# A change to a kernel

A Trainium2 kernel in Tile. Each change is traced through the code before it is run; then its result is given, and at the end why.

## The inputs

From the reference program:

~~~python
kernel_name = 'mk_flamingo_gated_d2_seqx_r4_77c49c'
~~~

The reference program's inputs, by name, type and shape:

~~~text
x: float32 [4, 512, 512]
ctx_2048: float32 [4, 512, 512]
mask_BxS2_bf1: bool [4, 512]
g_xattn: float32 [2]
g_ffn: float32 [2]
L0_ffn_w1: float32 [2048, 512]
L0_ffn_w2: float32 [512, 2048]
L1_xattn_Wq: float32 [512, 512]
L1_xattn_Wk: float32 [512, 128]
L1_xattn_Wv: float32 [512, 128]
L1_xattn_Wo: float32 [512, 512]
L1_ffn_router_w: float32 [8, 512]
L1_ffn_gate_w: float32 [8, 512, 352]
L1_ffn_up_w: float32 [8, 512, 352]
L1_ffn_down_w: float32 [8, 352, 512]
L1_ffn_s_gate_w: float32 [512, 704]
L1_ffn_s_gate_b: float32 [704]
L1_ffn_s_up_w: float32 [512, 704]
L1_ffn_s_up_b: float32 [704]
L1_ffn_s_down_w: float32 [704, 512]
L1_ffn_s_down_b: float32 [512]
~~~

## The kernel

This version passes the check below. Parts that the changes do not touch are left out, as marked.

~~~python
import math
from contextlib import ExitStack, nullcontext
import concourse.bass as bass
import concourse.tile as tile
from concourse import mybir
from concourse._compat import with_exitstack
from concourse.bass_types import dram_disjoint_views
from concourse.masks import make_identity
F32 = mybir.dt.float32
BF16 = mybir.dt.bfloat16
I32 = mybir.dt.int32
I16 = mybir.dt.int16
U8 = mybir.dt.uint8
AF = mybir.ActivationFunctionType
ALU = mybir.AluOpType
AX = mybir.AxisListType
PSUM = bass.MemoryType.PSUM
P = 128
B, S, D = 4, 512, 512
NT = B * S // P
TB = S // P
DC = D // P
INNER = 4 * D
IC = INNER // P
NH, NG, DH = 16, 4, 32
HPG = NH // NG
E, I = 8, 352
ICH = ((0, 128), (128, 128), (256, 96))
MT = 2 * B * S // P + E - 1
RW = D + 2
WR = 2 * DC * I + len(ICH) * D
SH = (3 * P, 2 * P + P // 2)
SWR = tuple(2 * DC * n + 3 * D for n in SH)
LN_EPS = 1e-5
FP8_MAX = 448.0
BIG = 1e30
# ... lines 37 to 59 left out
):
    nc = tc.nc
    const = ctx.enter_context(tc.tile_pool(name="const", bufs=1))
    small = ctx.enter_context(tc.tile_pool(name="small", bufs=4))
    ps_big = ctx.enter_context(tc.tile_pool(name="ps_big", bufs=3, space=PSUM))
    ps_acc = ctx.enter_context(tc.tile_pool(name="ps_acc", bufs=2, space=PSUM))
    def big(name):
        return ps_big.tile([P, 2, 512], F32, tag="big", name=name)
    def acc(name):
        return ps_acc.tile([P, 512], F32, tag="acc", name=name)
    ident = const.tile([P, P], F32, name="ident")
    make_identity(nc, ident)
    ones = const.tile([P, P], F32, name="ones")
    nc.gpsimd.memset(ones, 1.0)
    mhalf = const.tile([P, 4], F32, name="mhalf")
    nc.gpsimd.memset(mhalf, -0.5)
    x_sb = const.tile([P, NT, D], F32, name="x_sb")
    x_t = x.rearrange("(t p) d -> p t d", p=P)
    out_t = out[: B * S, :].rearrange("(t p) d -> p t d", p=P)
    gates = const.tile([P, 4], F32, name="gates")
    tg = const.tile([P, 4], F32, name="tg")
    moew = ctx.enter_context(tc.tile_pool(name="moew", bufs=1))
    def place(k, name, dtype=F32):
        n = SWR[0] if k == 0 else WR
        return moew.tile([P, n if dtype == F32 else 2 * n], dtype, tag=f"place_{k}", name=name)
# ... lines 85 to 87 left out
    mk = const.tile([P, B, TB], F32, name="mk")
    mbias = const.tile([P, B, TB], F32, name="mbias")
    def layer_norm_stats(b, tag, add=nc.vector):
        t0 = b * TB
        mv = small.tile([P, TB, 2], F32, tag="mv", name=f"mv_{tag}_{t0}")
        for i in range(TB):
            st = small.tile([P, 6], F32, tag="st", name=f"st_{tag}_{t0 + i}")
            nc.vector.bn_stats(st, x_sb[:, t0 + i, :])
            nc.vector.bn_aggr(mv[:, i, :], st)
        ve = small.tile([P, TB], F32, tag="ve", name=f"ve_{tag}_{t0}")
        add.tensor_scalar_add(ve, mv[:, :, 1], LN_EPS)
        rstd = small.tile([P, TB], F32, tag="rstd", name=f"rstd_{tag}_{t0}")
        nc.gpsimd.tensor_tensor(rstd, ve, mhalf, ALU.pow)
        return mv, rstd
    def layer_norm(dst, t, i, mv, rstd):
        nc.vector.tensor_scalar(
            dst, x_sb[:, t, :], mv[:, i, 0:1], rstd[:, i : i + 1], ALU.subtract, ALU.mult
        )
    def fp8_round(y, e):
        nc.vector.tensor_scalar(
            e.bitcast(I32), y.bitcast(I32), 0x7F800000, None, ALU.bitwise_and
        )
        nc.vector.tensor_scalar(e, e, 2.0**-6, 1.5 * 2.0**20, ALU.max, ALU.mult)
        nc.vector.tensor_tensor(y, y, e, ALU.add)
        nc.vector.tensor_tensor(y, y, e, ALU.subtract)
    def split3(dst, src, rest):
        nc.scalar.copy(dst[:, 0, :], src)
        nc.vector.tensor_tensor(rest, src, dst[:, 0, :], ALU.subtract)
        nc.scalar.copy(dst[:, 1, :], rest)
        nc.vector.tensor_tensor(dst[:, 2, :], rest, dst[:, 1, :], ALU.subtract)
    row_tables = place(1, "row_tables", BF16)
# ... lines 119 to 123 left out
    def tables(pool):
        place_i = pool.tile([P, 1], I32, name="place_i")
        nc.gpsimd.iota(place_i, [[0, 1]], base=0, channel_multiplier=1)
        nc.vector.tensor_single_scalar(place_i, place_i, 31, ALU.bitwise_and)
        place = pool.tile([P, 1], F32, name="place")
        nc.vector.tensor_copy(place, place_i)
        base = pool.tile([P, 1], F32, name="base")
        for i in range(HPG):
            nc.gpsimd.memset(base[32 * i : 32 * i + 32, :], 2.0 ** (-0.5 * (i + 1)))
        def col(name):
            return pool.tile([P, 1], F32, name=name)
        part = [col(f"part_{r}") for r in range(3)]
# ... lines 136 to 148 left out
        wide = pool.tile([P, S], BF16, name="wide")
# ... lines 150 to 156 left out
        ali = pool.tile([P, S], F32, name="ali")
# ... lines 158 to 161 left out
        ali3 = pool.tile([P, 3, S], BF16, name="ali3")
        ali_rest = pool.tile([P, S], F32, name="ali_rest")
# ... lines 164 to 172 left out
        mrow8 = pool.tile([B, S], U8, name="mrow8")
        nc.sync.dma_start(out=mrow8, in_=mask_row.rearrange("o b s -> (o b) s"))
        mrow = pool.tile([B, S], BF16, name="mrow")
# ... lines 176 to 182 left out
    state = {"pend": None}
    groups = [(b, g) for b in range(B) for g in range(NG)]
    WHOLE, LOW, HIGH = slice(0, S), slice(0, S // 2), slice(S // 2, S)
    def product(*args, **how):
        tc.keep_in_program_order(nc.tensor.matmul(*args, **how))
    def keys(b, g):
        k4 = qk.tile([P, S], F32, tag="k4", name=f"k4_{b}_{g}", bufs=5)
        for i in range(HPG):
            fetch = nc.sync.dma_start(
                out=k4[32 * i : 32 * i + 32, :], in_=kT[32 * g : 32 * g + 32, b, :]
            )
        state["fetch"] = fetch.ins
        state["k4", b, g] = k4
    def row_stats_c(b):
        state["c", b] = layer_norm_stats(b, "c", nc.gpsimd)
        state["xnT", b] = one.tile([P, DC, S], F32, tag="xnT", name=f"xnT_{b}", bufs=2)
    def row_turn(b, i, tp, copy=nc.scalar.copy):
        t = b * TB + i
        v = npool.tile([P, D], F32, tag="v", name=f"vc_{t}")
        layer_norm(v, t, i, *state["c", b])
        for dc in range(DC):
            tc.keep_in_program_order(
                nc.tensor.transpose(
                    tp[:, dc * P : (dc + 1) * P], v[:, dc * P : (dc + 1) * P], ident
                )
            )
        xT = state["xnT", b][:, :, i * P : (i + 1) * P]
        return lambda: copy(xT, tp.rearrange("p (c q) -> p c q", q=P))
    def queries(b, g, dc, cols=WHOLE):
# ... lines 212 to 222 left out
        if last:
            qT = qk.tile([P, S], F32, tag="qT", name=f"qT_{b}_{g}", bufs=4)
# ... lines 225 to 231 left out
    def scores(name, lhs_row, rhs_row, lhs, rhs):
        sc = [big(f"{name}_{j}") for j in range(2)]
        for own, (left, right) in enumerate(((lhs_row, rhs_row), (lhs, rhs))):
            for i in range(HPG):
                product(
                    sc[i // 2][:, i % 2, :],
                    lhsT=left(i),
                    rhs=right(i),
                    start=own == 0,
                    stop=own == 1,
                )
        return sc
    def maxima(b, g, i):
        qT, k4 = state["qT", b, g], state["k4", b, g]
        if i == 0:
            state["nmax", b, g] = npool.tile([P, TB, HPG], F32, tag="nmax", name=f"nmax_{b}_{g}")
# ... lines 248 to 260 left out
    def split_maxima(b, g):
        nmax = state.pop(("nmax", b, g))
        parts = npool.tile([P, TB, HPG, 3], BF16, tag="parts", name=f"parts_{b}_{g}")
        for k in range(3):
            nc.gpsimd.tensor_copy(parts[:, :, :, k], nmax)
            if k < 2:
                nc.gpsimd.tensor_tensor(nmax, nmax, parts[:, :, :, k], ALU.subtract)
        state["parts", b, g] = parts
    def turn_maxima(b, g, tp):
# ... lines 270 to 278 left out
        def rows():
            neg3 = npool.tile([3 * HPG, S], BF16, tag="neg3", name=f"neg3_{b}_{g}")
            nc.scalar.copy(neg3, tp[: 3 * HPG, :])
            for i in range(HPG):
                nc.sync.dma_start(
                    out=by_query[b % 2][32 * i + 3 + B : 32 * i + 6 + B, g, :],
                    in_=neg3[3 * i : 3 * i + 3, :],
                )
        return rows
    def weigh(b, g, kc, ex):
# ... lines 289 to 299 left out
        if kc == TB - 1:
            if g == 0:
                state["attnT", b] = epool.tile(
# ... lines 303 to 305 left out
    def add_up(b, g, kc, ex):
# ... lines 307 to 311 left out
        else:
            part = epool.tile([P, HPG, S], F32, tag="part", name=f"part_{b}_{g}_{kc}", bufs=2)
# ... lines 314 to 320 left out
    def sums(b, g):
        parts = state.pop(("sum", b, g))
        sm = acc(f"sm_{b}_{g}")
        for k, part in enumerate(parts):
# ... lines 325 to 332 left out
        state["rec", b, g] = epool.tile([P, S], F32, tag="rec", name=f"rec_{b}_{g}", bufs=2)
        nc.scalar.copy(state["rec", b, g], sm)
    def divide(b, g, u):
        at = state["attnT", b][:, g, u * P : (u + 1) * P]
        r = state["rec", b, g][:, u * P : (u + 1) * P]
        tc.keep_in_program_order(nc.vector.reciprocal(r, r))
        nc.gpsimd.tensor_tensor(at, at, r, ALU.mult)
    def weights(b, g, kc):
# ... lines 341 to 349 left out
        ex = epool.tile([P, HPG, S], F32, tag="ex", name=f"ex_{b}_{g}_{kc}", bufs=4)
# ... lines 351 to 363 left out
        o_ps = state["o_ps"]
# ... lines 365 to 376 left out
    def asked(n):
        b, g = groups[n]
        return [(lambda cols=WHOLE, dc=dc: queries(b, g, dc, cols)) for dc in range(DC)]
    def given(t):
        b, i = divmod(t, TB)
        return [(lambda cols=WHOLE, g=g: project(b, i, g, cols)) for g in range(NG)]
    last_n = len(groups) - 1
    ahead, behind = {}, {}
    def stand(where, n, u, f, cols=WHOLE):
        where.setdefault((n, u), []).append(lambda: f(cols))
    def halves(n, u, whole, half):
        stand(ahead, n, u, whole)
        stand(ahead, n, u, half, LOW)
        stand(behind, n, u, half, HIGH)
    def stand_sums(where, n, u, m):
        where.setdefault((n, u), []).append(lambda: sums(*groups[m]))
# ... lines 393 to 464 left out
    with ExitStack() as l0:
        w12 = l0.enter_context(tc.tile_pool(name="w12", bufs=1))
        w1q = place(2, "w1q", BF16)[:, : DC * INNER]
        w2q = w12.tile([P, IC * D], BF16, name="w2q")
        wmean = w12.tile([P, 2], F32, name="wmean")
        with ExitStack() as ph:
            other = ExitStack()
            cpool = other.enter_context(tc.tile_pool(name="cpool", bufs=3, side="right"))
            apool = other.enter_context(tc.tile_pool(name="apool", bufs=2, side="right"))
            wkv = other.enter_context(tc.tile_pool(name="wkv", bufs=1, side="right"))
            bpool = ph.enter_context(tc.tile_pool(name="bpool", bufs=2))
            pin = tc.keep_in_program_order
            def load_batch(b):
                c = cpool.tile([P, DC, S], F32, tag="ctx", name=f"ctx_{b}")
                src = ctxT[b].rearrange("(c p) n -> p c n", p=P)
                for dc in [slice(k, k + 1) for k in range(DC)] if b == 0 else [slice(DC)]:
                    nc.sync.dma_start(out=c[:, dc, :], in_=src[:, dc, :])
                state["ctx", b] = c
            def load_rows(b):
                for ts in [slice(t, t + 1) for t in range(TB)] if b == 0 else [slice(b * TB, b * TB + TB)]:
                    nc.sync.dma_start(out=x_sb[:, ts, :], in_=x_t[:, ts, :])
# ... lines 486 to 490 left out
            wk_sb = wkv.tile([P, DC, NG * DH], F32, name="wk_sb")
            wv_sb = wkv.tile([P, DC, NG * DH], F32, name="wv_sb")
            nc.sync.dma_start(out=wk_sb, in_=wk.rearrange("(c p) n -> p c n", p=P))
            nc.sync.dma_start(out=wv_sb, in_=wv.rearrange("(c p) n -> p c n", p=P))
            def key_mask():
                mk8 = wkv.tile([P, B, TB], U8, name="mk8")
# ... lines 497 to 506 left out
                anyk = wkv.tile([P, B], F32, name="anyk")
# ... lines 508 to 515 left out
            def load_weight(stg, k, src):
                rows = src.shape[0] // (4 * P)
                for c in range(4):
                    w = stg.tile([P, 2048], F32, tag="stage", name=f"stage_{k}_{c}")
                    nc.sync.dma_start(
                        out=w.rearrange("p (a f) -> p a f", a=rows),
                        in_=src[c * rows * P : (c + 1) * rows * P, :].rearrange(
                            "(a p) f -> p a f", p=P
                        ),
                    )
                    state["stage", k, c] = w
                state["sums", k] = small.tile([P, 4], F32, tag="wsum", name=f"wsum_{k}")
            def weight_sum(k, c, dst):
                nc.scalar.activation(
                    dst[:, c * 2048 : (c + 1) * 2048],
                    state["stage", k, c],
                    AF.Abs,
                    accum_out=state["sums", k][:, c : c + 1],
                )
            def weight_mean(k):
                tot = small.tile([P, 1], F32, tag="wtot", name=f"wtot_{k}")
                nc.vector.tensor_reduce(tot, state["sums", k], AX.X, ALU.add)
                tot_ps = acc(f"tot_ps_{k}")
                nc.tensor.matmul(tot_ps[:, 0:1], lhsT=ones, rhs=tot, start=True, stop=True)
                nc.vector.tensor_scalar(
                    wmean[:, k : k + 1], tot_ps[:, 0:1], 1.0 / (INNER * D), 1e-5, ALU.mult, ALU.max
                )
                state["wscale", k] = small.tile([P, 1], F32, tag="wscale", name=f"wscale_{k}")
                nc.vector.reciprocal(state["wscale", k], wmean[:, k : k + 1])
            def weight_round(k, c, dst):
                w = dst[:, c * 2048 : (c + 1) * 2048]
                nc.scalar.mul(w.bitcast(I16), state["stage", k, c], state["wscale", k])
                nc.vector.tensor_scalar(w, w.bitcast(I16), -1.0, 1.0, ALU.max, ALU.min)
            def cross_context(b):
# ... lines 550 to 576 left out
                am = small.tile([P, 16], F32, tag="cam", name=f"cam_{b}", bufs=2)
# ... lines 578 to 583 left out
                peak = small.tile([16, 1], F32, tag="cpeak", name=f"cpeak_{b}", bufs=2)
                nc.vector.tensor_reduce(peak, tp[:16, :P], AX.X, ALU.max)
                wide = small.tile([16, P], F32, tag="cwide", name=f"cwide_{b}", bufs=2)
                nc.vector.tensor_copy(wide, peak.to_broadcast([16, P]))
                nc.tensor.transpose(tp[:, P : P + 16], wide, ident[:16, :16])
                safe = small.tile([P, 16], F32, tag="csafe", name=f"csafe_{b}", bufs=2)
                nc.vector.tensor_scalar_max(safe, tp[:, P : P + 16], 1e-6)
                up = small.tile([P, 16], F32, tag="cup", name=f"cup_{b}", bufs=2)
# ... lines 592 to 595 left out
                for dc in range(DC):
# ... lines 597 to 601 left out
                    e = apool.tile([P, 512], F32, tag="e", name=f"ce_{b}_{dc}")
# ... lines 603 to 606 left out
            def cross_stats(b):
                state["a", b] = layer_norm_stats(b, "a")
            def cross_rows(t):
                v = apool.tile([P, D], F32, tag="v", name=f"va_{t}", bufs=3)
                layer_norm(v, t, t % TB, *state["a", t // TB])
                vb = v.rearrange("p (c q) -> p c q", q=P)
                am = small.tile([P, DC], F32, tag="xam", name=f"xam_{t}")
                nc.vector.tensor_reduce(am, vb, AX.X, ALU.max, apply_absolute_value=True)
                nc.vector.tensor_scalar_max(am, am, 1e-4)
                up = small.tile([P, DC], F32, tag="xup", name=f"xup_{t}")
# ... lines 617 to 623 left out
                e = apool.tile([P, 512], F32, tag="e", name=f"xe_{t}")
# ... lines 625 to 628 left out
            def cross_product(t):
# ... lines 630 to 635 left out
                vT = apool.tile([P, DC, P], F32, tag="vT", name=f"vTa_{t}")
# ... lines 637 to 649 left out
            wout = w12.tile([P, 2], F32, name="wout")
            def scales_left(k):
                o = wout[:, k : k + 1]
                nc.vector.tensor_scalar_mul(o, wmean[:, k : k + 1], 1.0 / 127.0)
                if k == 1:
                    nc.vector.tensor_tensor(o, o, tg[:, 2:3], ALU.mult)
            def norm_scale(ss, n, times, width, tag):
                c = small.tile([P, TB], F32, tag="nc", name=f"nc_{tag}")
                nc.vector.tensor_scalar(
                    c[:, :n], ss, 1e-24 / times, times / width, ALU.max, ALU.mult
                )
                nc.gpsimd.tensor_tensor(c[:, :n], c[:, :n], mhalf[:, :n], ALU.pow)
                return c
            def row_stats(t):
                i = t % TB
                if i == 0:
                    state["mv"] = small.tile([P, TB, 2], F32, tag="mv", name=f"mv_b_{t}")
                mv = state["mv"]
                st = small.tile([P, 6], F32, tag="st", name=f"st_b_{t}")
# ... lines 669 to 672 left out
                ve = small.tile([P, TB], F32, tag="ve", name=f"ve_b_{t}")
                nc.vector.tensor_scalar_add(ve, mv[:, :, 1], LN_EPS)
                rstd = small.tile([P, TB], F32, tag="rstd", name=f"rstd_b_{t}")
                nc.gpsimd.tensor_tensor(rstd, ve, mhalf, ALU.pow)
                state["norm", t // TB] = mv, rstd
            def row_norm(t):
                b, i = divmod(t, TB)
                mv, rstd = state["norm", b]
                if i == 0:
                    state["am", b] = small.tile([P, TB], F32, tag="bam", name=f"bam_{b}")
                v = bpool.tile([P, D], F32, tag="vb", name=f"vb_{t}", bufs=6)
# ... lines 684 to 690 left out
                msq = small.tile([P, TB], F32, tag="msq", name=f"msq_{b}", bufs=2)
# ... lines 692 to 696 left out
                qs = small.tile([P, TB], F32, tag="nqs", name=f"nqs_x{b}", bufs=2)
# ... lines 698 to 700 left out
                state["qs", b] = qs
            def turn(dst, src):
                state["turned"] = nc.sync.dma_start_transpose(out=dst, in_=src).ins
            def to_bf16(q, late=False):
                w = q.bitcast(BF16)
                cut = nc.vector.tensor_scalar(w, q, -128.0, 127.0, ALU.max, ALU.min)
                if late:
                    pin(cut)
                return w
            def row_quant(t):
                b, i = divmod(t, TB)
                xq = bpool.tile([P, D], I16, tag="xq", name=f"xq_{t}")
                pin(nc.scalar.mul(xq, state.pop(("vb", t)), state["qs", b][:, i : i + 1]))
                xqT = bpool.tile([P, DC, P], I16, tag="xqT", name=f"xqT_{t}", bufs=3)
                turn(xqT, xq)
                state["xqT", t] = xqT
            def row_ready(t):
                state["xqT", t] = to_bf16(state["xqT", t])
            def hidden(t):
                xqT, osc = state.pop(("xqT", t)), state["am", t // TB][:, t % TB : t % TB + 1]
                h = state["hpool"].tile([P, INNER], F32, tag="h", name=f"h_{t}")
# ... lines 722 to 743 left out
            def hidden_scales(t):
                h = state["h", t]
                hq = state["hpool"].tile([P, INNER], I16, tag="hq", name=f"hq_{t}")
                hss = small.tile([P, 1], F32, tag="hss", name=f"hss_{t}")
                pin(nc.scalar.activation(hq.bitcast(BF16), h, AF.Square, accum_out=hss))
                ham = small.tile([P, 1], F32, tag="ham", name=f"ham_{t}")
# ... lines 750 to 756 left out
                qs = small.tile([P, 1], F32, tag="hqs", name=f"hqs_{t}")
# ... lines 758 to 761 left out
            def hidden_quant(t):
                h, (hq, qs, osc) = state.pop(("h", t)), state.pop(("hq", t))
                pin(nc.scalar.mul(hq, h, qs))
                hqT = state["hpool"].tile([P, IC, P], I16, tag="hqT", name=f"hqT_{t}")
                turn(hqT, hq)
                state["hqT", t] = hqT, osc
            def down(t):
                hqT, osc = state.pop(("hqT", t))
                hqT = to_bf16(hqT, t >= NT - 2)
                o_ps = acc(f"ob_{t}")
                for c in range(IC):
                    nc.tensor.matmul(
                        o_ps,
                        lhsT=hqT[:, c, :],
                        rhs=w2q[:, c * D : (c + 1) * D],
                        start=c == 0,
                        stop=c == IC - 1,
                    )
                nc.vector.scalar_tensor_tensor(
                    x_sb[:, t, :], o_ps, osc, x_sb[:, t, :], ALU.mult, ALU.add
                )
            def at(t, *what):
                if 0 <= t < NT:
                    for f in what:
                        f(t)
            def go(pieces, n=1):
                for _ in range(n):
                    next(pieces, None)
# ... lines 790 to 815 left out
            with ExitStack() as first:
                stg = first.enter_context(tc.tile_pool(name="stg", bufs=4))
# ... lines 818 to 827 left out
                def w(f, k, *cs):
                    return [lambda c=c: f(k, c, wd[k]) for c in cs]
# ... lines 830 to 843 left out
            hpool = ph.enter_context(tc.tile_pool(name="hpool", bufs=2))
# ... lines 845 to 851 left out
            with tc.tile_pool(name="tmp", bufs=1) as tmp:
                made = tables(tmp)
                def made_here():
                    with tc.issue_after(state["peak"]), tc.issue_after(state["turned"]):
                        go(made)
                        if s == 6:
                            key_mask()
# ... lines 859 to 862 left out
            qk = other.enter_context(tc.tile_pool(name="qk", bufs=2, side="right"))
            npool = other.enter_context(tc.tile_pool(name="npool", bufs=2, side="right"))
            one = other.enter_context(tc.tile_pool(name="one", bufs=1, side="right"))
            wq_sb = one.tile([P, DC, D], F32, name="wq_sb")
            nc.sync.dma_start(out=wq_sb, in_=wq.rearrange("(c p) n -> p c n", p=P))
            ident_h = one.tile([P, P], BF16, name="ident_h")
# ... lines 869 to 894 left out
            turn_units(1, 0)
            down(last - 2)
            hidden_quant(last)
            turn_units(1, 1)
            down(last - 1)
            turn_units(1, 2)
            down(last)
            turn_units(1, 3)
    with attention as ph:
        epool = ph.enter_context(tc.tile_pool(name="epool", bufs=3))
        wo_sb = place(2, "wo")[:, : DC * D].rearrange("p (c n) -> p c n", c=DC)
        nc.sync.dma_start(out=wo_sb, in_=wo.rearrange("(c p) n -> p c n", p=P))
        rt_sb = const.tile([P, DC, E], F32, name="rt_sb")
        nc.sync.dma_start(out=rt_sb, in_=routerT.rearrange("(c p) e -> p c e", p=P))
        sgb = const.tile([P, 2, 3], F32, name="sgb")
        sub = const.tile([P, 2, 3], F32, name="sub")
        nc.sync.dma_start(out=sgb, in_=s_gate_b)
        nc.sync.dma_start(out=sub, in_=s_up_b)
        dram = ctx.enter_context(tc.tile_pool(name="dram", bufs=1, space=bass.MemoryType.DRAM))
        slots = dram.tile([MT * P, RW], F32, name="slots")
        empty = row_tables[:, 3 * NG * S + B * P :][:, : 2 * RW].bitcast(F32)
        nc.gpsimd.memset(empty, 0.0)
        nc.gpsimd.iota(
            empty[:, D : D + 1].bitcast(I32), [[0, 1]], base=B * S, channel_multiplier=1
        )
        def clear_slots(j0, j1):
            if j0 < j1:
                nc.sync.dma_start(
                    out=slots[j0 * P : j1 * P, :].rearrange("(j p) d -> p j d", p=P),
                    in_=empty.unsqueeze(1).to_broadcast([P, j1 - j0, RW]),
                )
        before = const.tile([P, P], BF16, name="before")
        nc.gpsimd.memset(before, 1.0)
        nc.gpsimd.affine_select(
            before, before, [[1, P]], ALU.is_gt, 0.0, base=0, channel_multiplier=-1
        )
        ones_h = const.tile([P, P], BF16, name="ones_h")
        nc.gpsimd.memset(ones_h, 1.0)
        for n in range(2, last_n + 3):
            for u in range(TB):
                turn_units(n, u)
            if n <= last_n:
                with tc.issue_after(state["fetch"]):
                    clear_slots(min(3 * (n - 2), MT), min(3 * (n - 2) + 3, MT))
        weigh(*state["pend"])
        o3[2]()
        o3[3]()
# ... lines 942 to 946 left out
    dpool = ctx.enter_context(tc.tile_pool(name="dpool", bufs=1))
    fpool = ctx.enter_context(tc.tile_pool(name="fpool", bufs=2))
    vx = dpool.tile([P, NT, RW], F32, name="vx")
    for t in range(NT):
        nc.gpsimd.iota(
            vx[:, t, D : D + 1].bitcast(I32), [[0, 1]], base=t * P, channel_multiplier=1
        )
    places = [place(k, f"w_{k}") for k in range(3)]
    sdb = dpool.tile([P, D], F32, name="sdb")
    nc.sync.dma_start(out=sdb, in_=s_down_b.partition_broadcast(P))
    nc.vector.tensor_scalar_mul(sdb, sdb, tg[:, 3:4])
    tile_no = dpool.tile([1, MT, E], F32, name="tile_no")
    nc.gpsimd.iota(
        tile_no,
        [[1, MT], [0, E]],
        base=0,
        channel_multiplier=0,
        allow_small_or_imprecise_dtypes=True,
    )
    def load_weights(src, k, **how):
        w = places[k][:, :WR]
        for part in (slice(0, 2 * DC * I), slice(2 * DC * I, WR)):
            nc.sync.dma_start(out=w[:, part], in_=src[:, part], **how)
        gw = w[:, : DC * I].rearrange("p (c i) -> p c i", c=DC)
        uw = w[:, DC * I : 2 * DC * I].rearrange("p (c i) -> p c i", c=DC)
        dw = w[:, 2 * DC * I :].rearrange("p (c d) -> p c d", c=len(ICH))
        return gw, uw, dw
    def load_shared(n):
        ni = SH[n]
        w = places[n][:, : SWR[n]]
        nc.sync.dma_start(out=w, in_=s_w[n, :, : SWR[n]])
        gw = w[:, : DC * ni].rearrange("p (c i) -> p c i", c=DC)
        uw = w[:, DC * ni : 2 * DC * ni].rearrange("p (c i) -> p c i", c=DC)
        return gw, uw, w[:, 2 * DC * ni :].rearrange("p (c d) -> p c d", c=3)
    shared_w = [load_shared(n) for n in range(2)]
    xnT = dpool.tile([P, DC, NT * P], F32, name="xnT_d")
    prob = dpool.tile([P, NT, E], F32, name="prob")
    def normed(b):
        mv, rstd = layer_norm_stats(b, "d", nc.gpsimd)
        lg = acc(f"lg_{b}")
        for i in range(TB):
            t = b * TB + i
            v = vx[:, t, :D]
            layer_norm(v, t, i, mv, rstd)
            tp = big(f"tpd_{t}")
            for dc in range(DC):
                nc.tensor.transpose(
                    tp[:, 0, dc * P : (dc + 1) * P], v[:, dc * P : (dc + 1) * P], ident
                )
            nc.scalar.copy(
                xnT[:, :, t * P : (t + 1) * P], tp[:, 0, :].rearrange("p (c q) -> p c q", q=P)
            )
            for dc in range(DC):
                nc.tensor.matmul(
                    lg[:, i * E : (i + 1) * E],
                    lhsT=xnT[:, dc, t * P : (t + 1) * P],
# ... lines 1003 to 1010 left out
    def gate_up(gu, n, c, h, tag):
        sg = fpool.tile([P, S], F32, tag="row", name=f"sg_{tag}", bufs=5)
        nc.scalar.activation(sg, gu[:, 0, :], AF.Silu, bias=sgb[:, n, c : c + 1])
        nc.vector.scalar_tensor_tensor(
            h, gu[:, 1, :], sub[:, n, c : c + 1], sg, ALU.add, ALU.mult
        )
    def shared_hidden(n, b, h, chunks):
        gw, uw, _ = shared_w[n]
        for c in range(chunks):
            gu = big(f"gu_{n}_{b}_{c}")
            for m, w in enumerate((gw, uw)):
                for dc in range(DC):
                    nc.tensor.matmul(
                        gu[:, m, :],
                        lhsT=w[:, dc, c * P : (c + 1) * P],
                        rhs=xnT[:, dc, b * S : (b + 1) * S],
                        start=dc == 0,
                        stop=dc == DC - 1,
                    )
            gate_up(gu, n, c, h[:, c, :], f"{n}_{b}_{c}")
    def shared_halves(b, h):
        gw, uw, _ = shared_w[1]
        gu = big(f"gu_h_{b}")
# ... lines 1034 to 1044 left out
    def hidden_rows(name):
        return fpool.tile([P, 3, S], F32, tag="h", name=name, bufs=3)
    def shared_down(b, h):
        dw = shared_w[0][2]
# ... lines 1049 to 1063 left out
        dw = shared_w[1][2]
# ... lines 1065 to 1090 left out
    pend = None
# ... lines 1092 to 1098 left out
        pend = (b, h)
    def rt(name, last=E, dtype=F32):
        return dpool.tile([P, NT, last], dtype, name=name)
    def bc(a):
        return a.to_broadcast([P, NT, E])
    top = rt("rtop", 1)
# ... lines 1105 to 1114 left out
    hot, mx = [], []
# ... lines 1116 to 1140 left out
    for t in range(NT):
        nc.tensor.matmul(
            pos_ps[:, 1, :E],
            lhsT=ones_h,
# ... lines 1145 to 1148 left out
    n_i = dpool.tile([P, E], I32, name="n_i")
    n_f = dpool.tile([P, E + 1], F32, name="n_f")
    nc.vector.tensor_scalar_add(n_f[:, 1:], pos_ps[:, 1, :E], P - 1.0)
    nc.vector.tensor_copy(n_i, n_f[:, 1:])
    nc.vector.tensor_single_scalar(n_i, n_i, 7, ALU.arith_shift_right)
    nc.gpsimd.memset(n_f[:, 0:1], 0.0)
    nc.vector.tensor_copy(n_f[:, 1:], n_i)
    for n in range(2, E + 1):
        nc.vector.tensor_tensor(n_f[:, n : n + 1], n_f[:, n : n + 1], n_f[:, n - 1 : n], ALU.add)
    of_f = dpool.tile([1, MT, E], F32, name="of_f")
    of_s = dpool.tile([1, MT], F32, name="of_s")
    of_i = dpool.tile([1, MT], I32, name="of_i")
    nc.vector.tensor_tensor(
        of_f, tile_no, n_f[0:1, 1:].unsqueeze(1).to_broadcast([1, MT, E]), ALU.is_ge
    )
    nc.vector.tensor_reduce(of_s, of_f, AX.X, ALU.add)
    nc.vector.tensor_scalar_min(of_s, of_s, E - 1.0)
    same = dpool.tile([1, MT], F32, name="same")
    nc.vector.memset(same[:, :3], 0.0)
    nc.vector.tensor_tensor(same[:, 3:], of_s[:, 3:], of_s[:, :-3], ALU.is_equal)
    nc.vector.scalar_tensor_tensor(of_s, same, float(E), of_s, ALU.mult, ALU.add)
    nc.vector.tensor_copy(of_i, of_s)
    used_i = dpool.tile([1, 1], I32, name="used_i")
    nc.vector.tensor_copy(used_i, n_f[0:1, E : E + 1])
    used = nc.values_load(used_i, min_val=0, max_val=MT)
    slot = rt("slot")
    first = dpool.tile([P, E], F32, name="first")
# ... lines 1176 to 1183 left out
    for n in range(2):
        w = rt(f"w{n}")
        g_f, g_i = rt(f"gof{n}", 1), rt(f"goi{n}", 1, I32)
        nc.vector.tensor_tensor(w, hot[n], slot, ALU.mult)
        nc.vector.tensor_reduce(g_f, w, AX.X, ALU.add)
        nc.vector.tensor_copy(g_i, g_f)
        go.append(g_i)
    nc.vector.tensor_tensor(top, mx[0], mx[1], ALU.add)
    nc.vector.reciprocal(top, top)
    nc.vector.tensor_scalar_mul(top, top, tg[:, 3:4])
    ways = dram_disjoint_views(slots, 2 * NT)
    for n in range(2):
        nc.gpsimd.tensor_tensor(vx[:, :, D + 1 : D + 2], mx[n], top, ALU.mult)
        for t in range(NT):
            nc.gpsimd.indirect_dma_start(
                out=ways[n * NT + t],
                out_offset=bass.IndirectOffsetOnAxis(ap=go[n][:, t, :], axis=0),
                in_=vx[:, t, :],
                in_offset=None,
                bounds_check=MT * P - 1,
                oob_is_err=False,
            )
    row_i = dpool.tile([P, MT, 2], F32, name="row_i")
    nc.sync.dma_start(
        out=row_i, in_=slots[:, D:].rearrange("(j p) n -> p j n", p=P), allow_slow_non_contiguous=True
    )
    for t in range(NT):
        nc.gpsimd.tensor_tensor(x_sb[:, t, :], x_sb[:, t, :], sdb, ALU.add)
    down = shared_down
    for b in range(0, B, 2):
        h = [hidden_rows(f"hd_1_{b}")]
        shared_hidden(1, b, h[0], 2)
        shared_halves(b, h[0][:, 2, :])
        down(*pend)
        h.append(hidden_rows(f"hd_1_{b + 1}"))
        shared_hidden(1, b + 1, h[1], 2)
        down, pend = shared_down_two, (b, h)
    down(*pend)
    def slot_rows(j):
        xr = fpool.tile([P, D], F32, tag="xr", name=f"xr_{j}", bufs=3)
        nc.sync.dma_start(out=xr, in_=slots[j * P : (j + 1) * P, :D])
        e = nc.sync.value_load(of_i[0:1, j : j + 1], min_val=0, max_val=2 * E - 1)
        w = load_weights(
            e_w[bass.ds(e % E, 1), :, :].rearrange("e p f -> (e p) f"), (j + 2) % 3, cond=e < E
        )
        tp = acc(f"tpe_{j}")
        for dc in range(DC):
            nc.tensor.transpose(
                tp[:, dc * P : (dc + 1) * P], xr[:, dc * P : (dc + 1) * P], ident
            )
        xT = fpool.tile([P, DC, P], F32, tag="xT", name=f"xT_{j}")
        nc.scalar.copy(xT, tp.rearrange("p (c q) -> p c q", q=P))
        return xT, w
    def slot_hidden(j, xT, w):
        gw, uw, dw = w
        gu = big(f"gue_{j}")
        for dc in range(DC):
            for m, wt in enumerate((gw, uw)):
                nc.tensor.matmul(
                    gu[:, m, :I],
                    lhsT=xT[:, dc, :],
                    rhs=wt[:, dc, :],
                    start=dc == 0,
                    stop=dc == DC - 1,
                )
        sg = fpool.tile([P, I], F32, tag="sge", name=f"sge_{j}", bufs=1)
        nc.scalar.activation(sg, gu[:, 0, :I], AF.Silu)
        h = fpool.tile([P, I], F32, tag="he", name=f"he_{j}", bufs=1)
        nc.vector.scalar_tensor_tensor(
            h, gu[:, 1, :I], row_i[:, j, 1:2], sg, ALU.mult, ALU.mult
        )
        return h, dw
    def slot_turn(j, h, dw):
        tp = acc(f"tph_e_{j}")
        for c, (i0, ni) in enumerate(ICH):
            nc.tensor.transpose(tp[:ni, c * P : (c + 1) * P], h[:, i0 : i0 + ni], ident)
        hT = fpool.tile([P, len(ICH), P], F32, tag="hT", name=f"hT_{j}")
        nc.vector.tensor_copy(hT[:, :2, :], tp[:, : 2 * P].rearrange("p (c q) -> p c q", q=P))
        nc.vector.tensor_copy(hT[:96, 2, :], tp[:96, 2 * P : 3 * P])
        return hT
    def slot_down(j, hT, dw):
        o_ps = big(f"oe_{j}")
        for c, (_, ni) in enumerate(ICH):
            nc.tensor.matmul(
                o_ps[:, 0, :],
                lhsT=hT[:ni, c, :],
                rhs=dw[:ni, c, :],
                start=c == 0,
                stop=c == len(ICH) - 1,
            )
        y = fpool.tile([P, D], F32, tag="row", name=f"ye_{j}", bufs=5)
        nc.scalar.copy(y, o_ps[:, 0, :])
        added = nc.gpsimd.indirect_dma_start(
            out=out,
            out_offset=bass.IndirectOffsetOnAxis(ap=row_i[:, j, 0:1].bitcast(I32), axis=0),
            in_=y,
            in_offset=None,
            bounds_check=B * S + P - 1,
            oob_is_err=True,
            compute_op=ALU.add,
        )
        if adds:
            tc.add_manual_dep(
                added.ins,
                adds[-1].ins.name,
                mybir.DependencyInfo(mybir.DependencyClass.Sync, mybir.DependencyReason.DATA),
                reason="rows added in turn",
            )
        adds.append(added)
    def slot_tiles(j0, j1):
        adds.clear()
        rows = slot_rows(j0)
        pend = None
        for j in range(j0, j1):
            got = slot_hidden(j, *rows)
            if pend is not None:
                hT = slot_turn(j - 1, *pend)
            if j + 1 < j1:
                rows = slot_rows(j + 1)
            if pend is not None:
                slot_down(j - 1, hT, *pend[1:])
            pend = got
        slot_down(j1 - 1, slot_turn(j1 - 1, *pend), *pend[1:])
    adds = []
    slot_tiles(0, MT - 3)
    with tc.If(used > MT - 3):
        slot_tiles(MT - 3, MT)
_INS = [
    "x", "ctxT", "mask_row", "mask_col", "g_xattn", "g_ffn", "w1T", "w2T", "wq", "wk", "wv", "wo",
    "routerT", "e_w", "s_w", "s_gate_b", "s_up_b", "s_down_b",
]
def _layout(inputs):
    import numpy as np
    a = {k: np.asarray(v) for k, v in inputs.items()}
    def by_partition(bias):
        return np.concatenate([bias, bias[-64:]]).reshape(2, 3, P).transpose(2, 0, 1)
    def by_row(gate, up, down):
        n = len(gate)
        full = np.zeros((n, len(ICH) * P, D), down.dtype)
        full[:, :I] = down
        parts = [w.reshape(n, -1, P, w.shape[2]).transpose(0, 2, 1, 3) for w in (gate, up, full)]
        return np.concatenate([w.reshape(n, P, -1) for w in parts], axis=2)
    def shared_rows(gate, up, down):
        down = np.concatenate([down, down[-64:]])
        parts = np.zeros((2, P, SWR[0]), down.dtype)
        i0 = 0
        for n, ni in enumerate(SH):
            w = [gate[:, i0 : i0 + ni], up[:, i0 : i0 + ni], down[n * 3 * P : (n + 1) * 3 * P]]
            w = [v.reshape(-1, P, v.shape[1]).transpose(1, 0, 2).reshape(P, -1) for v in w]
            parts[n, :, : SWR[n]] = np.concatenate(w, axis=1)
            i0 += ni
        return parts
    mask = a["mask_BxS2_bf1"].view(np.uint8)
    got = {
        "x": a["x"].reshape(B * S, D),
        "ctxT": a["ctx_2048"].transpose(0, 2, 1),
        "mask_row": mask.reshape(1, B, S),
        "mask_col": mask.reshape(B, TB, P).transpose(2, 0, 1),
        "g_xattn": a["g_xattn"],
# ... lines 1343 to 1357 left out
def kernel(**inputs):
# ... lines 1359 to 1362 left out
    for name, a in _layout(inputs).items():
        arrays[f"in_{name}_dram"] = a
        dt = mybir.dt.from_np(a.dtype)
        args.append(nc.dram_tensor(f"in_{name}_dram", a.shape, dt, kind="ExternalInput").ap())
    args.append(nc.dram_tensor("out_dram", (B * S + P, D), F32, kind="ExternalOutput").ap())
# ... lines 1368 to 1372 left out
~~~

## The check

Each version is built for the chip and then run in the instruction-level simulator with its race detector on. The run must end, and the outputs must be finite and agree with the reference within bounds. A version can fail by a data race, a semaphore race, a deadlock, NaN or inf, wrong values, a read of memory that it has not written, or a refusal by the build. The simulator fills memory that was never written with NaN and refuses most reads of bytes that still belong to an earlier tile. Tile gives a tile its slot at its first write; tiles of one tag take their slots in the order in which the code first writes them, while other ready work may be reordered; a deadlock over slots is found when the kernel is built.

## Change 1, to the kernel above

~~~diff
--- before.py
+++ after.py
@@ -946,11 +946,16 @@
                 f()
     dpool = ctx.enter_context(tc.tile_pool(name="dpool", bufs=1))
     fpool = ctx.enter_context(tc.tile_pool(name="fpool", bufs=2))
-    vx = dpool.tile([P, NT, RW], F32, name="vx")
+    def piece(name, shape, dtype=F32):
+        p = dpool.tile([P, RW], F32, tag="piece", name=name, bufs=NT)
+        n = math.prod(shape)
+        p = p[:, :n] if dtype == F32 else p[:, : n // 2].bitcast(dtype)
+        if len(shape) == 3:
+            p = p.rearrange("p (k c q) -> p k c q", k=shape[0], c=shape[1])
+        return p
+    vx = [piece(f"vx_{t}", (RW,)) for t in range(NT)]
     for t in range(NT):
-        nc.gpsimd.iota(
-            vx[:, t, D : D + 1].bitcast(I32), [[0, 1]], base=t * P, channel_multiplier=1
-        )
+        nc.gpsimd.iota(vx[t][:, D : D + 1].bitcast(I32), [[0, 1]], base=t * P, channel_multiplier=1)
     places = [place(k, f"w_{k}") for k in range(3)]
     sdb = dpool.tile([P, D], F32, name="sdb")
     nc.sync.dma_start(out=sdb, in_=s_down_b.partition_broadcast(P))
@@ -963,14 +968,19 @@
         channel_multiplier=0,
         allow_small_or_imprecise_dtypes=True,
     )
-    def load_weights(src, k, **how):
-        w = places[k][:, :WR]
-        for part in (slice(0, 2 * DC * I), slice(2 * DC * I, WR)):
-            nc.sync.dma_start(out=w[:, part], in_=src[:, part], **how)
-        gw = w[:, : DC * I].rearrange("p (c i) -> p c i", c=DC)
-        uw = w[:, DC * I : 2 * DC * I].rearrange("p (c i) -> p c i", c=DC)
-        dw = w[:, 2 * DC * I :].rearrange("p (c d) -> p c d", c=len(ICH))
-        return gw, uw, dw
+    def in_halves(a):
+        return a.bitcast(I16).rearrange("p (n k) -> p k n", k=2)
+    GU, DOWN = slice(0, 2 * DC * I), slice(2 * DC * I, WR)
+    def load_weights(j, part):
+        if part == GU:
+            state["expert", j] = nc.sync.value_load(
+                of_i[0:1, j : j + 1], min_val=0, max_val=2 * E - 1
+            )
+        e = state["expert", j]
+        src = e_w[bass.ds(e % E, 1), :, :].rearrange("e p f -> (e p) f")
+        w = places[2 - 2 * (j % 2)][:, part]
+        nc.sync.dma_start(out=w, in_=src[:, part], cond=e < E)
+        return w
     def load_shared(n):
         ni = SH[n]
         w = places[n][:, : SWR[n]]
@@ -986,8 +996,11 @@
         lg = acc(f"lg_{b}")
         for i in range(TB):
             t = b * TB + i
-            v = vx[:, t, :D]
+            v = fpool.tile([P, D], F32, tag="vd", name=f"vd_{t}")
             layer_norm(v, t, i, mv, rstd)
+            nc.scalar.copy(
+                vx[t][:, :D].bitcast(I16).rearrange("p (k n) -> p k n", k=2), in_halves(v)
+            )
             tp = big(f"tpd_{t}")
             for dc in range(DC):
                 nc.tensor.transpose(
@@ -1164,8 +1177,8 @@
     nc.vector.tensor_reduce(of_s, of_f, AX.X, ALU.add)
     nc.vector.tensor_scalar_min(of_s, of_s, E - 1.0)
     same = dpool.tile([1, MT], F32, name="same")
-    nc.vector.memset(same[:, :3], 0.0)
-    nc.vector.tensor_tensor(same[:, 3:], of_s[:, 3:], of_s[:, :-3], ALU.is_equal)
+    nc.vector.memset(same[:, :2], 0.0)
+    nc.vector.tensor_tensor(same[:, 2:], of_s[:, 2:], of_s[:, :-2], ALU.is_equal)
     nc.vector.scalar_tensor_tensor(of_s, same, float(E), of_s, ALU.mult, ALU.add)
     nc.vector.tensor_copy(of_i, of_s)
     used_i = dpool.tile([1, 1], I32, name="used_i")
@@ -1193,12 +1206,12 @@
     nc.vector.tensor_scalar_mul(top, top, tg[:, 3:4])
     ways = dram_disjoint_views(slots, 2 * NT)
     for n in range(2):
-        nc.gpsimd.tensor_tensor(vx[:, :, D + 1 : D + 2], mx[n], top, ALU.mult)
         for t in range(NT):
+            nc.vector.tensor_tensor(vx[t][:, D + 1 :], mx[n][:, t, :], top[:, t, :], ALU.mult)
             nc.gpsimd.indirect_dma_start(
                 out=ways[n * NT + t],
                 out_offset=bass.IndirectOffsetOnAxis(ap=go[n][:, t, :], axis=0),
-                in_=vx[:, t, :],
+                in_=vx[t],
                 in_offset=None,
                 bounds_check=MT * P - 1,
                 oob_is_err=False,
@@ -1219,60 +1232,71 @@
         shared_hidden(1, b + 1, h[1], 2)
         down, pend = shared_down_two, (b, h)
     down(*pend)
+    IP = len(ICH) * P
+    hps = [dpool.tile([P, 2, IP], I16, name=f"hp_{k}") for k in range(2)]
+    for hp in hps:
+        nc.gpsimd.memset(hp, 0)
     def slot_rows(j):
-        xr = fpool.tile([P, D], F32, tag="xr", name=f"xr_{j}", bufs=3)
-        nc.sync.dma_start(out=xr, in_=slots[j * P : (j + 1) * P, :D])
-        e = nc.sync.value_load(of_i[0:1, j : j + 1], min_val=0, max_val=2 * E - 1)
-        w = load_weights(
-            e_w[bass.ds(e % E, 1), :, :].rearrange("e p f -> (e p) f"), (j + 2) % 3, cond=e < E
-        )
-        tp = acc(f"tpe_{j}")
-        for dc in range(DC):
-            nc.tensor.transpose(
-                tp[:, dc * P : (dc + 1) * P], xr[:, dc * P : (dc + 1) * P], ident
-            )
-        xT = fpool.tile([P, DC, P], F32, tag="xT", name=f"xT_{j}")
-        nc.scalar.copy(xT, tp.rearrange("p (c q) -> p c q", q=P))
-        return xT, w
+        xp = piece(f"xp_{j}", (2, DC, P), I16)
+        nc.scalar.dma_start_transpose(
+            out=xp.rearrange("p k c q -> p (k c) q"),
+            in_=slots[j * P : (j + 1) * P, :D].bitcast(I16),
+        )
+        return xp
+    def slot_ready(j, xp):
+        xT = piece(f"xT_{j}", (D,))
+        nc.vector.tensor_copy(in_halves(xT), xp.rearrange("p k c q -> p k (c q)"))
+        return xT
     def slot_hidden(j, xT, w):
-        gw, uw, dw = w
         gu = big(f"gue_{j}")
         for dc in range(DC):
-            for m, wt in enumerate((gw, uw)):
+            for m in range(2):
                 nc.tensor.matmul(
                     gu[:, m, :I],
-                    lhsT=xT[:, dc, :],
-                    rhs=wt[:, dc, :],
+                    lhsT=xT[:, dc * P : (dc + 1) * P],
+                    rhs=w[:, (m * DC + dc) * I : (m * DC + dc + 1) * I],
                     start=dc == 0,
                     stop=dc == DC - 1,
                 )
-        sg = fpool.tile([P, I], F32, tag="sge", name=f"sge_{j}", bufs=1)
+        sg = piece(f"sge_{j}", (I,))
         nc.scalar.activation(sg, gu[:, 0, :I], AF.Silu)
-        h = fpool.tile([P, I], F32, tag="he", name=f"he_{j}", bufs=1)
+        h = piece(f"he_{j}", (I,))
         nc.vector.scalar_tensor_tensor(
             h, gu[:, 1, :I], row_i[:, j, 1:2], sg, ALU.mult, ALU.mult
         )
-        return h, dw
-    def slot_turn(j, h, dw):
+        return h
+    def slot_halves(j, h):
+        hp = hps[j % 2]
+        nc.vector.tensor_copy(hp[:, :, :I], in_halves(h))
+        hq = piece(f"hqe_{j}", (2, len(ICH), P), I16)
+        nc.scalar.dma_start_transpose(
+            out=hq.rearrange("p k c q -> p (k c) q"), in_=hp.rearrange("p k n -> p (k n)")
+        )
+        return hq
+    def slot_whole(j, hq):
+        hT = piece(f"hT_{j}", (IP,))
+        nc.vector.tensor_copy(in_halves(hT), hq.rearrange("p k c q -> p k (c q)"))
+        return hT
+    def slot_turn(j, h):
         tp = acc(f"tph_e_{j}")
         for c, (i0, ni) in enumerate(ICH):
             nc.tensor.transpose(tp[:ni, c * P : (c + 1) * P], h[:, i0 : i0 + ni], ident)
-        hT = fpool.tile([P, len(ICH), P], F32, tag="hT", name=f"hT_{j}")
-        nc.vector.tensor_copy(hT[:, :2, :], tp[:, : 2 * P].rearrange("p (c q) -> p c q", q=P))
-        nc.vector.tensor_copy(hT[:96, 2, :], tp[:96, 2 * P : 3 * P])
+        hT = piece(f"hT_{j}", (IP,))
+        nc.vector.tensor_copy(hT[:, : 2 * P], tp[:, : 2 * P])
+        nc.vector.tensor_copy(hT[:96, 2 * P :], tp[:96, 2 * P : 3 * P])
         return hT
-    def slot_down(j, hT, dw):
-        o_ps = big(f"oe_{j}")
+    def slot_down(j, hT, w):
+        o_ps = acc(f"oe_{j}")
         for c, (_, ni) in enumerate(ICH):
             nc.tensor.matmul(
-                o_ps[:, 0, :],
-                lhsT=hT[:ni, c, :],
-                rhs=dw[:ni, c, :],
+                o_ps,
+                lhsT=hT[:ni, c * P : (c + 1) * P],
+                rhs=w[:ni, c * D : (c + 1) * D],
                 start=c == 0,
                 stop=c == len(ICH) - 1,
             )
         y = fpool.tile([P, D], F32, tag="row", name=f"ye_{j}", bufs=5)
-        nc.scalar.copy(y, o_ps[:, 0, :])
+        nc.scalar.copy(y, o_ps)
         added = nc.gpsimd.indirect_dma_start(
             out=out,
             out_offset=bass.IndirectOffsetOnAxis(ap=row_i[:, j, 0:1].bitcast(I32), axis=0),
@@ -1292,18 +1316,27 @@
         adds.append(added)
     def slot_tiles(j0, j1):
         adds.clear()
-        rows = slot_rows(j0)
-        pend = None
+        gu, down, xp, hq = {}, {}, {}, {}
+        for j in range(j0, min(j0 + 2, j1)):
+            xp[j] = slot_rows(j)
+            gu[j] = load_weights(j, GU)
+            down[j] = load_weights(j, DOWN)
+        xT = slot_ready(j0, xp.pop(j0))
         for j in range(j0, j1):
-            got = slot_hidden(j, *rows)
-            if pend is not None:
-                hT = slot_turn(j - 1, *pend)
+            if j + 2 < j1:
+                xp[j + 2] = slot_rows(j + 2)
+            h = slot_hidden(j, xT, gu.pop(j))
+            if j + 2 < j1:
+                gu[j + 2] = load_weights(j + 2, GU)
             if j + 1 < j1:
-                rows = slot_rows(j + 1)
-            if pend is not None:
-                slot_down(j - 1, hT, *pend[1:])
-            pend = got
-        slot_down(j1 - 1, slot_turn(j1 - 1, *pend), *pend[1:])
+                xT = slot_ready(j + 1, xp.pop(j + 1))
+                hq[j] = slot_halves(j, h)
+            if j - 2 >= j0:
+                slot_down(j - 2, slot_whole(j - 2, hq.pop(j - 2)), down.pop(j - 2))
+                down[j] = load_weights(j, DOWN)
+        for j in (j1 - 2, j1 - 1):
+            hT = slot_whole(j, hq.pop(j)) if j in hq else slot_turn(j, h)
+            slot_down(j, hT, down.pop(j))
     adds = []
     slot_tiles(0, MT - 3)
     with tc.If(used > MT - 3):
~~~

### Trace

1. The hunks, in order. Constants: NT=16, DC=4, I=352, RW=514, MT=32+7=39, WR=2816+1536=4352, IP=384.
- `piece`: new tag "piece" in dpool, [P,514] F32, bufs=16; `vx` becomes 16 such tiles.
- `in_halves`, `load_weights(j, part)`: gate/up and down load separately into `places[2 - 2*(j%2)]`.
- `normed`: `v` moves to fpool tag "vd"; a ScalarE copy splits it into two I16 planes in `vx[t][:, :D]`.
- `same`: distance 3 becomes 2.
- Scatter loop: weight column written per tile on VectorE; source `vx[t]`.
- `hps` (two I16 [P,2,384], zeroed); `slot_rows` is a transposing DMA from `slots`; `slot_ready`, `slot_halves`, `slot_whole` are new; xp, xT, sg, h, hq, hT take tag "piece"; `slot_down` uses tag "acc".
- `slot_tiles`: new order, two tiles ahead.

2. Do the planes carry the bits? `in_halves(v)` gives [p,k,n] = 16-bit half k of element n. The copy puts low halves in I16 columns 0..511 and high halves in 512..1023. ScalarE and VectorE compute in fp32, which holds every int16 exactly; the passing code already writes `w.bitcast(I16)` from `nc.scalar.mul`, and here the values are whole numbers in range. The Trainium skill, "VectorE: DVE Perf Modes", states integers are exact below 2^24. Columns 512 and 513 stay F32 words: iota writes 512, the multiply writes 513, so all 514 words have a writer before the scatter. Empty slots hold zeros in both planes, which rebuild 0.0.

3. Layout after the transpose. The source is [128,1024] I16, the destination [p, 8, 128]; this is the form of `turn(xqT, xq)`, block m holding columns m*128+p. Block m = k*4+c is plane k, chunk c. `slot_ready` writes `in_halves(xT)[p,k,c*128+q]`, so `xT[:, dc*P:(dc+1)*P]` is chunk dc with tokens along the free axis, as the old `xT[:, dc, :]`. xp uses n//2=512 words of 514. For h: `hp[:, :, :352]` is written, 352..383 keep the memset zeros; 768 columns give six blocks k*3+c; hq uses 384 words. `slot_down` reads `hT[:96, 256:384]` for chunk 2, columns 256..351 of h. The Trainium skill, "DMA: Bandwidth & Descriptors", asks for an HWDGE queue, SBUF destination, 2-byte elements and partitions in multiples of 16; the scalar queue, I16 (the type `turn` uses) and 128 partitions meet these. The earlier sync-queue transposes feed layers that finish before `slots` is filled.

4. Weight slices. `rhs` offset (m*4+dc)*352 is gate for m=0, up from 1408 for m=1, ending at 2816. Down: `w[:ni, c*512:(c+1)*512]`, ending at 1536. Even j uses places[2], odd j places[0], whose size SWR[0]=8*384+1536=4608 covers 4352. places[0] also holds shared weights; it is one tile, so the load for j=1 follows its readers `shared_hidden(0)` and `down(*pend)`, traced earlier.

5. The skip. `same[j]` is set when the expert equals that of j-2, which sits in the same place; then e≥E and `cond` drops both loads. GU for j+2 is traced after `slot_hidden(j)`. DOWN for j is traced after `slot_down(j-2)` at trip j and read at trip j+2. DOWN for j0, j0+1 is loaded in the prologue; `j - 2 >= j0` starts at j0+2, so nothing loads twice. For j0=0, j1=36: trip 35 runs `slot_down(33)` and loads DOWN 35; the tail handles 34 through hq and 35 through `slot_turn`. For j0=36: 36 and 37 load in the prologue, over tiles 34 and 35 in the same parity; trip 38 downs 36 and loads DOWN 38; tail 37 (hq made at trip 37) and 38. A skipped 36 relies on 34, which always ran, or on whatever earlier load 34 itself relied on. Tiles 0 and 1 always load since `same[:, :2]` is zero.

6. Slots of "piece". The 16 `vx` tiles fill all 16 slots until their second scatter ends. The scatters need `go`, `mx`, `top`, none of which takes a piece. xp_0 needs `slots` complete anyway, so every slot is free by then. Write order: xp0, xp1, xT0; trip 0: xp2, sg0, h0, xT1, hq0; trip 1: xp3, sg1, h1, xT2, hq1; trip 2: xp4, sg2, h2, xT3, hq2, hT0; later trips six each, the last two fewer. Longest life: hq_j is read at the end of trip j+2, when hT_j is written. Between hq2 and hT2 come hT0, six of trip 3, five of trip 4, so hT2 is 13 allocations later, under 16. xp_{j+2} is read at trip j+1 by `slot_ready`, about ten later. Each release thus depends only on instructions traced before the allocation that wants the slot. On the scalar queue the order per trip is transpose xp, Silu, transpose hq, copy y; each waits on work traced earlier, so no cycle forms. No piece is alive across `tc.If`: the tail consumes hq_34 and h_35 outside it.

7. Reuse of `hps`. hp[j%2] is rewritten at trip j+2 while its transposing DMA from trip j may be in flight; it is one tile with a write after a read, which Tile orders by the DMA's completion. The weight column of `vx[t]` for n=1 likewise follows scatter n=0 of that tile. The read of `slots` by the transpose replaces a plain read of the same rows and columns, `slots[j*P:(j+1)*P, :D]`, under the same name.

8. PSUM. "acc" has 2 slots: oe_j per trip, and in the tail oe_34, tph_35, oe_35; tph is copied out before oe_35 accumulates, and oe_34 is freed by its copy. "big" now holds only gue. Gate and up groups use separate banks of `gu`.

9. Space, bytes a partition. vx stays about 16×2056, padded perhaps to 2080. Removed: xr 6144, xT 4096, sge 1408, he 1408, hT 3072, in all 16128. Added: vd 4096, hps 3072. The total falls by about 9 KiB.

10. Left out: the end of `normed`, the loop around `pend`, the routing lines 1105–1148 and 1176–1183, and the first store to `out`; the diff has no hunk there, and the printed lines show no other use of `vx`.

11. Forecast. No fault follows from the printed lines. The riskiest new access is the transposing DMA from strided DRAM rows of pitch 514 words, viewed as I16, into a slice of a piece tile, where a refusal by the build would come first if any; the listed constraints of step 3 are met. Second is the 16-slot tag, closed by the distance of 13. The version should pass.

Verdict before the run: it passes the check (chance of passing: 66 in 100).

### Result

The version produced NaN or inf.

~~~text
NonfiniteError: vx_0_5534 has 150 nan elements, 0.2279912451361868%
~~~

## Trying a fix

The message's percentage gives 150 / 65792, and 65792 is 128 × 514: one whole `vx` tile read as F32, as the scatter's `in_=vx[t]` does. Change 1 stores two I16 planes there, so 256 words per row pair the low halves of two elements. Such a word's exponent bits are arbitrary and all ones about once in 256: 32768 / 256 is 128, near 150. Step 2 checked the bits, not the type by which the scatter reads them. The repair must move these words as integers. `slots` receives the same words, so it becomes I32, with its clearing source and the `row_i` load matched so that no DMA casts. The transposing DMAs already read I16.

~~~diff
--- before.py
+++ after.py
@@ -912,9 +912,9 @@
         nc.sync.dma_start(out=sub, in_=s_up_b)
         dram = ctx.enter_context(tc.tile_pool(name="dram", bufs=1, space=bass.MemoryType.DRAM))
-        slots = dram.tile([MT * P, RW], F32, name="slots")
-        empty = row_tables[:, 3 * NG * S + B * P :][:, : 2 * RW].bitcast(F32)
-        nc.gpsimd.memset(empty, 0.0)
+        slots = dram.tile([MT * P, RW], I32, name="slots")
+        empty = row_tables[:, 3 * NG * S + B * P :][:, : 2 * RW].bitcast(I32)
+        nc.gpsimd.memset(empty, 0)
         nc.gpsimd.iota(
-            empty[:, D : D + 1].bitcast(I32), [[0, 1]], base=B * S, channel_multiplier=1
+            empty[:, D : D + 1], [[0, 1]], base=B * S, channel_multiplier=1
         )
         def clear_slots(j0, j1):
@@ -1212,5 +1212,5 @@
                 out=ways[n * NT + t],
                 out_offset=bass.IndirectOffsetOnAxis(ap=go[n][:, t, :], axis=0),
-                in_=vx[t],
+                in_=vx[t].bitcast(I32),
                 in_offset=None,
                 bounds_check=MT * P - 1,
@@ -1219,5 +1219,5 @@
     row_i = dpool.tile([P, MT, 2], F32, name="row_i")
     nc.sync.dma_start(
-        out=row_i, in_=slots[:, D:].rearrange("(j p) n -> p j n", p=P), allow_slow_non_contiguous=True
+        out=row_i.bitcast(I32), in_=slots[:, D:].rearrange("(j p) n -> p j n", p=P), allow_slow_non_contiguous=True
     )
     for t in range(NT):
~~~

Every access that spans plane words now has an integer type, in which no pattern is NaN. Sizes, strides, offsets and dependencies stay as they were, and no space is added. `row_i` keeps its bits and is still used as F32 weights and I32 indices. The risks are a left-out use of `slots` or `empty` as F32, and a fault in the later transposes, the slot order or the weight reuse that the early stop hid. A pass is more likely than not. Chance of passing: 74 in 100.

The patched version passed the check.

The run confirms that the integer types remove the NaN report and that the change then passes; the patched version was not run on a chip. It quiets the check: the scatter moves the same bits to the same rows as before, and no arithmetic changes. No overlap and no part of the change is given up. `slots`, `empty` and `row_i` were mended together, so no run shows which of them was needed.

## Why change 1 failed

What decides the case is the type under which the words are read on the way. The simulator refuses NaN patterns in most operands read as a float, this scatter's source among them, not only in outputs; this rule comes from the message and from the run that passed with integer types. A plane of low halves is no fp32 number, although the planes together keep all its bits. Words made of two high halves were safe: their exponent field comes from a real value.

Before the change the same scatter read real normalised values in the first 512 words of each row. The Trainium skill, "DMA: Bandwidth & Descriptors", describes an ordinary DMA copy as a memcpy that casts only when the dtypes differ or the destination is float32r, so only the checker objects to these words.

The trace in hindsight. Step 2 stopped short. Its "all 514 words have a writer before the scatter" is true but not enough: it followed the I16 view and the writers, and did not read a plane word as the fp32 that the scatter sees. The printed code showed it: `dpool.tile([P, RW], F32, tag="piece", ...)`, `piece(f"vx_{t}", (RW,))`, `in_=vx[t]` without a bitcast, and `slots` F32. Step 11, "No fault follows from the printed lines", is therefore false, and it ranked first the transposing DMA, which the patched version leaves as it was. The counts of steps 6 and 9 that decide hold: 13 allocations, 16128 bytes removed, 7168 added.

To carry over. When a change repacks raw bits through a bitcast view into a float-declared tile, check the dtype under which every later instruction, DMAs included, reads those words, and whether the packed pattern can have an all-ones exponent.
